# A change to a kernel

A Trainium2 kernel in raw Bass for eight cores. Each change is traced through the code before it is run; then its result is given, and at the end why.

## The inputs

From the reference program:

~~~python
kernel_name = 'mk_seq_postln_d1_jaxref_1024_9ee564'
~~~

The reference program's inputs, by name, type and shape, before any split over the cores:

~~~text
L0_attn_x: float32 [8, 2048, 1024]
L0_attn_W_DQ: float32 [1024, 256]
L0_attn_W_UQ: float32 [256, 1024]
L0_attn_W_QR: float32 [256, 512]
L0_attn_W_DKV: float32 [1024, 256]
L0_attn_W_UK: float32 [256, 1024]
L0_attn_W_UV: float32 [256, 1024]
L0_attn_W_KR: float32 [1024, 32]
L0_attn_W_O: float32 [1024, 1024]
L0_ffn_W_fc: float32 [4096, 1024]
L0_ffn_b_fc: float32 [4096]
L0_ffn_A_fc: float32 [16, 1024]
L0_ffn_B_fc: float32 [4096, 16]
L0_ffn_W_proj: float32 [1024, 4096]
L0_ffn_b_proj: float32 [1024]
L0_ffn_A_proj: float32 [16, 4096]
L0_ffn_B_proj: float32 [1024, 16]
~~~

## The kernel

This version passes the check below. Parts that the changes do not touch are left out, as marked.

~~~python
import itertools
import math
import numpy as np
import concourse.bass as bass
import concourse.mybir as mybir
from concourse.bass_utils import run_bass_kernel_spmd
F32 = mybir.dt.float32
F16 = mybir.dt.float16
BF16 = mybir.dt.bfloat16
I8 = mybir.dt.int8
AF = mybir.ActivationFunctionType
ALU = mybir.AluOpType
AXX = mybir.AxisListType.X
S = 2048
D = 1024
H = 16
DH = 64
DHR = 32
DL = 256
DQK = DH + DHR
FF = 4096
RL = 16
MAGIC = 12582912.0
ISQ = 1.0 / math.sqrt(float(DQK))
TC = 256
NTC = S // TC
HI = math.exp(80.0 * ISQ)
LO = math.exp(-80.0 * ISQ)
NPAIR = 8
def pair_units():
    units = []
    for qb in range(4):
        for kt in range(4 * qb + 1):
            units.append((qb, [kt]))
        units += [(qb, [4 * qb + 3, 4 * qb + 1]), (qb, [4 * qb + 2])]
    return units
TILES = pair_units()
NU = len(TILES)
NG = NU * NPAIR
QB_END = [sum(1 for qb, _ in TILES if qb <= b) for b in range(4)]
LAG = 5
NPT = 8
NK = 64
def parts(u):
    qb, kts = TILES[u]
    out, o = [], 0
    for kt in kts:
        qlo = max(512 * qb, 128 * kt)
        out.append((kt, qlo, 512 * qb + 512 - qlo, o))
        o += out[-1][2]
    return out
def width(u):
    return sum(n for _, _, n, _ in parts(u))
def diagonal(u):
    qb, kts = TILES[u]
    return 128 * sum(kt >= 4 * qb for kt in kts)
CLIPS = list(itertools.accumulate(
    (diagonal(g % NU) > 0) + (width(g % NU) > diagonal(g % NU)) for g in range(NG)))
SCALE_AT = NG - 26
def block_end(n):
    return NU * (n // 4) + QB_END[n % 4] - 1
LN_AT = {block_end(n) + LAG: n for n in range(4 * NPAIR)}
EXP_AT = {g + 1: n for g, n in LN_AT.items()}
NORM_AT = {g + 2: n for g, n in LN_AT.items()}
NEXT_AT = (5, 12, 18, 29)
def score_items():
    items = []
    for c in range(NPAIR):
        for u in range(NU):
            items.append(("unit", NU * c + u, 0))
            if u in NEXT_AT and c + 1 < NPAIR:
                items.append(("next", c + 1, NEXT_AT.index(u)))
            if NU * c + u == SCALE_AT + 8:
                items.append(("scale", 0, 0))
    return items
ITEMS = score_items()
def build():
    nc = bass.Bass("TRN2", target_bir_lowering=False)
    def din(name, shape):
        return nc.dram_tensor(name, list(shape), F32, kind="ExternalInput")
# ... lines 81 to 100 left out
    out = nc.dram_tensor("out", [D, S], F32, kind="ExternalOutput")
    base = (nc.sbuf_base + 63) // 64 * 64
    def at(name, shape, dtype, off):
        size = shape[1] * mybir.dt.size(dtype)
        assert off % 32 == 0 and base + off + size <= nc.sbuf_top, name
        return nc.alloc_sbuf_tensor_at(name, list(shape), dtype, offset=base + off)
    XA = at("XA", [128, 8 * S], BF16, 0)
    def xa(i, tok, n):
        c = 4096 * (tok // 512) + 512 * i + tok % 512
        return XA[:, c:c + n]
    WQR = at("WQR", [128, 4 * H * DHR], BF16, 139776)
    WUV = at("WUV", [128, 2 * D], BF16, 143872)
    WDQ = at("WDQ", [128, 8 * DL], BF16, 147968)
    WDKV = at("WDKV", [128, 8 * DL], BF16, 152064)
    WKR = at("WKR", [128, 16 * DHR], BF16, 156160)
    RC = at("RC", [128, S], BF16, 157184)
    RDm = at("RDm", [128, S], BF16, 161280)
    RT = [at("RT%d" % i, [128, 512], BF16, 165376 + 1024 * i) for i in range(2)]
    CQ = at("CQ", [128, 2 * S], BF16, 32768)
    CKV = at("CKV", [128, 2 * S], BF16, 40960)
    QRt = at("QRt", [128, 4 * S], BF16, 49152)
    WUQ = at("WUQ", [128, 2 * D], BF16, 65536)
    WUK = at("WUK", [128, 2 * D], BF16, 69632)
    KRt = at("KRt", [32, S], BF16, 193024)
    QK = [at("QK%d" % b, [128, 4 * S], BF16, 73728 + 16384 * b) for b in range(2)]
    QH = [[QK[b][:, 2048 * i:2048 * i + 2048] for i in range(2)] for b in range(2)]
    KH = [[QK[b][:, 4096 + 2048 * i:6144 + 2048 * i] for i in range(2)] for b in range(2)]
    VP = at("VP", [128, 16 * D], BF16, 106496)
    PTB = [at("PT%d" % i, [128, 1024], BF16, 139264 + 2048 * i) for i in range(NPT)]
    RD = [at("RD%d" % i, [128, 512], F32, 155648 + 2048 * i) for i in range(2)]
    STG = at("STG", [128, 4096], F32, 176640)
    WOB = at("WOB", [128, 8 * D], BF16, 193024)
    TRI = at("TRI", [128, 512], BF16, 209408)
    ONES = at("ONES", [128, 64], BF16, 176128)
    QX = [at("QX%d" % i, [128, 1024], F32, 163840 + 4096 * i) for i in range(3)]
    XR = [at("XR%d" % i, [128, 4096], F32, 32768 + 16384 * i) for i in range(3)]
    AFT = at("AFT", [128, 1024], BF16, 81920)
    APT = at("APT", [128, 1024], BF16, 83968)
    BSF = at("BSF", [128, 1024], BF16, 86016)
    BSP = at("BSP", [128, 1024], BF16, 88064)
    RTF = at("RTF", [128, 32 * D], BF16, 90112)
    RTP = [at("RTP%d" % i, [128, 4096], BF16, o) for i, o in
           enumerate([163840, 49152, 57344, 65536, 73728, 32768, 40960, 155648])]
    YB = [at("YB%d" % i, [128, 512], BF16, 155648 + 1024 * i) for i in range(2)]
    YQ = [at("YQ%d" % i, [128, 512], BF16, 157696 + 1024 * i) for i in range(2)]
    MBC = at("MBC", [128, 512], F32, 159744)
    RSC = at("RSC", [128, 512], F32, 161792)
    UPt = at("UPt", [128, TC], BF16, 172032)
    PTMP = [at("PTMP%d" % i, [128, TC], F32, 172544 + 1024 * i) for i in range(2)]
    TSQ = [at("TSQ%d" % i, [128, TC], BF16, 174592 + 512 * i) for i in range(2)]
    UO = at("UO", [128, 512], BF16, 175616)
    UZ = [at("UZ%d" % r, [128, 512], BF16, 185856 + 1024 * r) for r in range(4)]
    HH = at("HH", [128, 32 * TC], BF16, 193024)
    OST = [at("OST%d" % i, [128, TC], F32, 176640 + 1024 * i) for i in range(4)]
    OSX = [at("OSX%d" % i, [128, TC], F32, 193024 + 1024 * i) for i in range(8)]
    MB2 = at("MB2", [128, TC], F32, 180736)
    RS2 = at("RS2", [128, TC], F32, 181760)
    MXW = at("MXW", [128, 64], F32, 210432)
    MXT = at("MXT", [1, 256], F32, 159744)
    MX1 = at("MX1", [1, 64], F32, 211328)
    MXR = at("MXR", [128, 2], F32, 211584)
    SML = at("SML", [128, 16], F32, 211616)
    ONERF = at("ONERF", [1, 128], F32, 211680)
    ONEM = at("ONEM", [128, 128], BF16, 212192)
    BFCS = at("BFCS", [128, 32], F32, 212448)
    BPRS = at("BPRS", [128, 8], F32, 212576)
    MAGC = at("MAGC", [128, 1], F32, 212608)
    BIG = nc.alloc_psum_tensor("BIG", [128, 1024], F32)
    PSD = [nc.alloc_psum_tensor("PSD%d" % i, [128, 1024], F32) for i in range(2)]
    PSB = [PSD[0][:, 0:512], PSD[0][:, 512:1024], PSD[1][:, 0:512], PSD[1][:, 512:1024]] + \
        [nc.alloc_psum_tensor("PS%d" % i, [128, 512], F32) for i in (4, 5)]
    BK = [PSB[0], PSB[1], PSB[2], PSB[3], PSB[4], PSB[5], BIG[:, 0:512], BIG[:, 512:1024]]
    OB = [PSB[4], BIG[:, 0:512]]
    DB = [PSB[5], BIG[:, 512:1024]]
    UPB = [BK[0], BK[2], BK[3], BK[1], BK[4]]
    DNB = [BK[4], BK[5], BK[1]]
    sem = nc.alloc_semaphore
# ... lines 178 to 201 left out
    s_ax = sem("s_ax")
    d_x2 = [sem("d_x2_%d" % i) for i in range(4)]
    s_mxr = sem("s_mxr")
    d_mx = sem("d_mx")
    s_mx1 = sem("s_mx1")
    s_smm = sem("s_smm")
    s_sml = sem("s_sml")
    d_wo = sem("d_wo")
    s_wom = sem("s_wom")
    s_y = sem("s_y")
    d_qw = [sem("d_qw%d" % i) for i in range(7)]
    s_q1 = sem("s_q1")
    s_q1v = sem("s_q1v")
    s_q2 = sem("s_q2")
    s_yc = sem("s_yc")
    s_sq1 = sem("s_sq1")
    s_st1 = sem("s_st1")
    s_l1 = sem("s_l1")
    s_l1n = sem("s_l1n")
    s_l1r = sem("s_l1r")
    s_sub = sem("s_sub")
    s_xt = sem("s_xt")
    d_bias = sem("d_bias")
    d_ad = sem("d_ad")
    s_um = sem("s_um")
# ... lines 227 to 244 left out
    for stage, nb in (("A", 0), ("A", 1), ("B", 0), ("A", 2), ("B", 1), ("A", 3), ("B", 2), ("B", 3)):
# ... lines 246 to 251 left out
    ON_ACT = ("kv", "q", "v")
    ON_DVE = ("kr", "qr", "qs")
    acts = list(itertools.accumulate(1 if g[0] in ON_ACT else 0 for g in groups))
    dves = list(itertools.accumulate(1 if g[0] in ON_DVE else 0 for g in groups))
    def evicted(e, j):
        kind, nb, _ = groups[j]
        if kind in ON_ACT:
            e.wait_ge(s_eva, acts[j])
        elif kind in ON_DVE:
            e.wait_ge(s_evd, dves[j])
        elif kind == "pq":
            e.wait_ge(s_qcp, nb + 1)
        else:
            e.wait_ge(s_kcp, nb + 1)
    def piece(k):
        if k < 32:
            return wFCr[128 * k:128 * k + 128, :], RTF[:, 1024 * k:1024 * k + 1024], 0
        r = (k - 32) % 4
        return (wPRr[128 * (k - 32):128 * (k - 32) + 128, :],
                RTP[(k - 32) // 4][:, 1024 * r:1024 * r + 1024], 3)
    BUF = [k % 7 if k < 28 else k % 4 for k in range(NK)]
    USE = [BUF[:k + 1].count(BUF[k]) for k in range(NK)]
    def slot_of(k):
        b = BUF[k]
        return STG[:, 1024 * b:1024 * b + 1024] if b < 4 else QX[b - 4][:, :]
    def landed(e, k):
        e.wait_ge(d_qw[BUF[k]], 16 * USE[k])
    def quant_upto(dc):
        return min(NK, 53 + 3 * dc)
    def normal_of(s):
        return (s - 10) // 8, (s - 10) % 8
    def qk_of(b, i, nb):
        return QK[b][64 * i:64 * i + 64, :].rearrange("p (k h t) -> p k h t", k=2, h=2)[
            :, :, i, 512 * nb:512 * nb + 512]
    def released(e, j):
        kind, a, nb = ITEMS[j]
        if kind == "unit":
            e.wait_ge(s_exp, a + 1)
        elif kind == "next":
            e.wait_ge(s_qcp, 4 * a + nb + 1)
            e.wait_ge(s_kcp, 4 * a + nb + 1)
        else:
            e.wait_ge(s_sml, 1)
    def heads2(t, a, b):
        return t[:, 0:1024].rearrange("p (h x) -> p h x", h=2)[:, :, a:b]
    def y2(t, dc):
        return xa(dc, TC * t, TC)
    def sp(e):
        e.dma_start(BFCS[:, :], bFC[:, :]).then_inc(d_bias, 16)
# ... lines 301 to 305 left out
        def rotary(c):
            e.wait_ge(s_qro, 13 + c // 2)
            for i, lo in ((0, 64), (1, 32)):
                h = 2 * c + i
                e.dma_start(QK[c % 2][lo:lo + 32, 2048 * i:2048 * i + 2048],
                            QRt[32 * (h % 4):32 * (h % 4) + 32,
                                2048 * (h // 4):2048 * (h // 4) + 2048]).then_inc(d_qr[c % 2], 16)
# ... lines 313 to 317 left out
        e.wait_ge(s_mxr, 2)
        e.dma_start(MXT[0:1, 0:256], MXR[:, 0:2]).then_inc(d_mx, 16)
        e.wait_ge(s_ax, 64)
        for k in range(NK):
            if USE[k] > 1:
                e.wait_ge(s_q2, k - BUF[:k][::-1].index(BUF[k]))
            e.dma_start(slot_of(k), piece(k)[0]).then_inc(d_qw[BUF[k]], 16)
        for n in range(8 * NTC):
            t, dc = n // 8, n % 8
            e.wait_ge(s_o2, n + 1)
            src = OSX[dc] if t == NTC - 1 else OST[n % 4]
            e.dma_start(out[128 * dc:128 * dc + 128, TC * t:TC * t + TC],
                        src[:, 0:TC]).then_inc(d_out[n % 4], 16)
        for i in range(4):
            e.wait_ge(d_out[i], 16 * 2 * NTC)
    def pool(e):
        def load(dst, src, done):
            e.dma_start(dst, src).then_inc(done, 16)
# ... lines 336 to 350 left out
        for ci in range(64):
            mat = wFCr if ci < 32 else wPRr
            j = ci % 32
            if ci >= 4:
                e.wait_ge(s_ax, ci - 3)
            e.dma_start(STG[:, 1024 * (ci % 4):1024 * (ci % 4) + 1024],
                        mat[128 * j:128 * j + 128, :]).then_inc(d_ax[ci % 4], 16)
            if ci >= 40 and ci % 2 == 0 and ci < 56:
                ds = (ci - 40) // 2
                if ds == 0:
                    e.wait_ge(d_kr[0], 32)
                    e.wait_ge(d_kr[1], 32)
                e.dma_start(WOB[:, 1024 * ds:1024 * ds + 1024],
                            wOr[128 * ds:128 * ds + 128, :]).then_inc(d_wo, 16)
        e.wait_ge(s_kcp, 4 * NPAIR)
        e.wait_ge(s_qcp, 4 * NPAIR)
        e.wait_ge(d_qr[1], 32 * 4)
        for i in range(12):
            nb, o = i // 4, 1024 * (i % 4)
            e.wait_ge(s_qk, NU * (NPAIR - 1) + NU * i // 13)
            e.dma_start(XR[nb][:, o:o + 1024],
                        xP[:, 4096 * nb + o:4096 * nb + o + 1024]).then_inc(d_x2[nb], 16)
        for dst, src in ((AFT, aFCp), (APT, aPRp), (BSF, bFCp), (BSP, bPRp)):
            e.wait_ge(s_qk, NG - 6)
            e.dma_start(dst[:, :], src[:, :]).then_inc(d_ad, 16)
        e.wait_ge(s_xt, 8)
        for o in range(0, 4096, 1024):
            e.dma_start(XR[0][:, o:o + 1024], xP[:, 12288 + o:13312 + o]).then_inc(d_x2[3], 16)
    def pe(e):
        for k, (kind, nb, m) in enumerate(groups):
# ... lines 381 to 398 left out
            else:
# ... lines 400 to 419 left out
                for l, (lhs, rhs) in enumerate(pairs):
                    mm = e.matmul(bank[:, 0:512], lhs, rhs, start=(l == 0), stop=(l == 1))
            mm.then_inc(s_mm0, 1)
        def scores(g, slot):
            c, u = g // NU, g % NU
            for i, rows in ((0, 96), (1, 128)):
                for kt, qlo, ext, at in parts(u):
                    for hf in range(2):
                        mm = e.matmul(
                            PSD[slot][64 * hf:64 * hf + 64, 512 * i + at:512 * i + at + ext],
                            KH[c % 2][i][0:rows, 128 * kt + 64 * hf:128 * kt + 64 * hf + 64],
                            QH[c % 2][i][0:rows, qlo:qlo + ext], start=True, stop=True)
            mm.then_inc(s_qk, 1)
        def produce(c, nb, slot):
            for k, (w, x) in enumerate(((WUQ, CQ), (WUK, CKV))):
                for l in range(2):
                    for i in range(2):
                        o = D * l + 128 * c + 64 * i
                        mm = e.matmul(PSD[slot][64 * i:64 * i + 64, 512 * k:512 * k + 512],
                                      w[:, o:o + 64],
                                      x[:, 2048 * l + 512 * nb:2048 * l + 512 * nb + 512],
                                      start=(l == 0), stop=(l == 1))
            mm.then_inc(s_prd, 1)
        def attend(g):
            c, u = g // NU, g % NU
# ... lines 445 to 457 left out
            for kt, qlo, ext, at in parts(u):
                lq = qlo - 512 * qb
                for i in range(2):
                    mm = e.matmul(DB[n % 2][64 * i:64 * i + 64, lq:lq + ext], ONES[:, :],
                                  PTB[g % NPT][:, 512 * i + at:512 * i + at + ext],
                                  start=first, stop=last)
            mm.then_inc(s_pv, 1)
        e.wait_ge(s_zero, 4)
        e.wait_ge(s_ones, 1)
        e.wait_ge(s_eva, acts[-1])
        e.wait_ge(s_evd, dves[-1])
        for j, (kind, a, nb) in enumerate(ITEMS):
# ... lines 470 to 477 left out
            if kind == "unit":
                scores(a, j % 2)
                if a >= LAG and (j + 1 == len(ITEMS) or ITEMS[j + 1][0] != "next"):
                    attend(a - LAG)
            elif kind == "next":
                produce(a, nb, j % 2)
                attend(ITEMS[j - 1][1] - LAG)
            else:
                e.wait_ge(s_mx1, 16)
                e.matmul(PSD[j % 2][:, 0:6], ONERF[0:1, :], MX1[0:1, 32:38], start=True,
# ... lines 488 to 490 left out
        def sums(s):
            nb, ds = s // 8, s % 8
            bank = 4 + 2 * (nb % 2)
            if ds == 0:
                if nb < 2:
                    e.wait_ge(s_nrm, 4 * NPAIR - 1 + nb)
                elif nb >= 2:
                    e.wait_ge(s_l1, 3 * (nb - 1))
            e.wait_ge(s_yc, s + 1)
            e.matmul(BK[bank][:, 0:512], ONEM[:, :], YB[s % 2][:, :],
                     start=(ds == 0), stop=(ds == 7))
            e.wait_ge(s_sq1, s + 1)
            e.matmul(BK[bank + 1][:, 0:512], ONEM[:, :], YQ[s % 2][:, :],
                     start=(ds == 0), stop=(ds == 7)).then_inc(s_st1, 1)
        def adapt(nb):
            if nb == 0:
                e.wait_ge(d_ad, 16 * 4)
                e.wait_ge(s_l1, 9)
            e.wait_ge(s_xt, 8 * nb + 8)
            for i in range(8):
                mm = e.matmul(BK[4 if nb == 0 else 3][:, 0:512], AFT[:, 128 * i:128 * i + 128],
                              xa(i, 512 * nb, 512), start=(i == 0), stop=(i == 7))
            mm.then_inc(s_um, 1)
        e.wait_ge(d_wo, 16 * 8)
        for s in range(32):
            nb, ds = s // 8, s % 8
            if ds == 0:
                e.wait_ge(s_nrm, 4 * NPAIR - 3 + nb)
            if s >= 4:
                e.wait_ge(s_y, s - 3)
            else:
                e.wait_ge(s_exp, NG)
            for hc in range(8):
                mm = e.matmul(BK[s % 4][:, 0:512],
                              WOB[:, 1024 * ds + 128 * hc:1024 * ds + 128 * hc + 128],
                              xa(hc, 512 * nb, 512), start=(hc == 0), stop=(hc == 7))
            mm.then_inc(s_wom, 1)
            if s >= 2:
                sums(s - 2)
# ... lines 530 to 533 left out
        def statistics(t, dc):
            n = 8 * t + dc
            if dc == 0:
                if t:
                    e.wait_ge(s_l2, 3 * t)
                else:
                    e.wait_ge(s_l1, 12)
            e.wait_ge(s_y2, n + 1)
            e.matmul(BK[6][:, 0:TC], ONEM[:, :], y2(t, dc),
                     start=(dc == 0), stop=(dc == 7))
            e.wait_ge(s_sq2, n + 1)
            e.matmul(BK[7][:, 0:TC], ONEM[:, :], TSQ[n % 2][:, 0:TC],
                     start=(dc == 0), stop=(dc == 7)).then_inc(s_stm, 1)
        def up(t, oc):
            k = 32 * t + oc
            if t == 0:
                e.wait_ge(s_q2, oc + 1)
            if oc == 0:
                e.wait_ge(s_uo, 5 + 4 * (t // 2) if t else 1)
                e.wait_ge(s_xt, 8 * (t // 2) + 8)
                if t:
                    e.wait_ge(s_upt, t)
                else:
                    e.wait_ge(s_y, 32)
            if t and oc in (3, 4):
                e.wait_ge(s_pa, 8 * t - 5 + oc)
            if oc >= 5:
                e.wait_ge(s_gelu, k - 4)
            for i in range(8):
                e.matmul(UPB[oc % 5][:, 0:TC], RTF[:, 1024 * oc + 128 * i:1024 * oc + 128 * i + 128],
                         xa(i, TC * t, TC), start=(i == 0), stop=False)
            q, r, o = oc // 4, oc % 4, TC * (t % 2)
            if t:
                lhs, rhs = BSF[:, 128 * q:128 * q + 128], UZ[r][:, o:o + TC]
            else:
                rows = slice(32 * r, 32 * r + 16)
                lhs, rhs = BSF[rows, 128 * q:128 * q + 128], UO[rows, o:o + TC]
            e.matmul(UPB[oc % 5][:, 0:TC], lhs, rhs, start=False, stop=True).then_inc(s_fc, 1)
        def down(t, dc):
            n = 8 * t + dc
            if t == 0:
                e.wait_ge(s_q2, 32 + 4 * dc + 4)
            if dc >= 3:
                e.wait_ge(s_pa, n - 2)
            elif dc < 2 and t:
                e.wait_ge(s_pa, n - 1)
            for f in range(32):
# ... lines 581 to 584 left out
        def adapter(t, dc):
            e.wait_ge(s_upt, t + 1)
            e.matmul(DNB[dc % 3][:, 0:TC], BSP[:, 128 * dc:128 * dc + 128], UPt[:, 0:TC],
                     start=False, stop=True).then_inc(s_pr, 1)
        for t in range(NTC):
            for oc in range(32):
                up(t, oc)
                if t and oc == 1:
                    statistics(t - 1, 7)
            e.wait_ge(s_gelu, 32 * t + 30)
            down(t, 0)
            e.wait_ge(s_gelu, 32 * t + 32)
            for f in range(32):
                j = f % 4
                mm = e.matmul(BK[0][32 * j:32 * j + 32, 0:TC], APT[:, 32 * f:32 * f + 32],
                              HH[:, TC * f:TC * f + TC], start=(f < 4), stop=(f >= 28))
            mm.then_inc(s_upm, 1)
            down(t, 1)
            adapter(t, 0)
# ... lines 604 to 613 left out
    def act(e):
        def logarithm(n):
            e.wait_ge(s_pv, block_end(n) + 1)
            if n >= 2:
                e.wait_ge(s_nrm, n - 1)
            e.activation(RD[n % 2][:, :], DB[n % 2][:, 0:512], AF.Ln).then_inc(s_dln, 1)
        def reciprocal(n):
            e.wait_ge(s_dln, n + 1)
            e.activation(RD[n % 2][:, :], RD[n % 2][:, :], AF.Exp, scale=-1.0).then_inc(s_rd, 1)
        def deviation(nb):
            e.wait_ge(s_l1, 3 * nb + 3)
            e.activation(RSC[:, :], RSC[:, :], AF.Ln).then_inc(s_l1n, 1)
            e.wait_ge(s_l1n, nb + 1)
            e.activation(RSC[:, :], RSC[:, :], AF.Exp, scale=-0.5).then_inc(s_l1r, 1)
        for k, (kind, nb, m) in enumerate(groups):
            bank = BK[k % 8]
            if kind in ON_ACT or kind == "pq":
                e.wait_ge(s_mm0, k + 1)
            if kind in ("kv", "q"):
                dst = CKV if kind == "kv" else CQ
                e.copy(dst[:, 2048 * m + 512 * nb:2048 * m + 512 * nb + 512],
                       bank[:, 0:512]).then_inc(s_eva, 1)
            elif kind == "v":
                o = D * (4 * nb + m // 2) + 512 * (m % 2)
                e.copy(VP[:, o:o + 512], bank[:, 0:512]).then_inc(s_eva, 1)
            elif kind == "pq":
                e.copy(QH[0][0][0:64, 512 * nb:512 * nb + 512], bank[0:64, 0:512])
                e.copy(QH[0][1][64:128, 512 * nb:512 * nb + 512],
                       bank[64:128, 0:512]).then_inc(s_qcp, 1)
        for j, (kind, a, nb) in enumerate(ITEMS):
            if kind == "unit":
                ext = width(a % NU)
                e.wait_ge(s_qk, a + 1)
                if a >= NPT:
                    e.wait_ge(s_pv, a - NPT + 1)
                e.activation(heads2(PTB[a % NPT], 0, ext), heads2(PSD[j % 2], 0, ext), AF.Exp,
                             scale=ISQ).then_inc(s_exp, 1)
                if a in LN_AT:
                    logarithm(LN_AT[a])
                if a in EXP_AT:
                    reciprocal(EXP_AT[a])
            elif kind == "next":
                e.wait_ge(s_prd, 4 * a + nb - 3)
                e.copy(qk_of(a % 2, 0, nb), PSD[j % 2][0:64, 0:1024].rearrange(
                    "p (k t) -> p k t", k=2)).then_inc(s_qcp, 1)
        logarithm(4 * NPAIR - 1)
        reciprocal(4 * NPAIR - 1)
        e.wait_ge(s_sml, 1)
        for s in range(32):
            nb, ds = s // 8, s % 8
            if s >= 7:
                sl = slot_of(s)
                landed(e, s)
                e.activation(sl, sl, AF.Identity, bias=MAGC[:, 0:1],
                             scale=SML[:, 0:1]).then_inc(s_q1, 1)
            y = XR[nb % 3][:, 512 * ds:512 * ds + 512]
            e.wait_ge(s_y, s + 1)
            if s == 0:
                e.wait_ge(s_nrm, 4 * NPAIR)
            if s >= 2:
                e.wait_ge(s_st1, s - 1)
            e.copy(YB[s % 2][:, :], y).then_inc(s_yc, 1)
            e.activation(YQ[s % 2][:, :], y, AF.Square).then_inc(s_sq1, 1)
            if s in (9, 17, 25):
                deviation(nb - 1)
        deviation(3)
        def deviations(t):
            e.wait_ge(s_l2, 3 * t + 3)
            e.activation(RS2[:, :], RS2[:, :], AF.Ln).then_inc(s_ln, 1)
            e.wait_ge(s_ln, t + 1)
            e.activation(RS2[:, :], RS2[:, :], AF.Exp, scale=-0.5).then_inc(s_rs, 1)
        e.wait_ge(d_bias, 32)
        for t in range(NTC):
            for oc in range(32):
                k = 32 * t + oc
                e.wait_ge(s_fc, k + 1)
                if t:
                    e.wait_ge(s_pr, 8 * t)
                e.activation(HH[:, TC * oc:TC * oc + TC], UPB[oc % 5][:, 0:TC], AF.Gelu,
                             bias=BFCS[:, oc:oc + 1], scale=SML[:, 2:3]).then_inc(s_gelu, 1)
            if t:
                deviations(t - 1)
            for dc in range(8):
# ... lines 697 to 700 left out
                e.activation(PTMP[n % 2][:, 0:TC], DNB[dc % 3][:, 0:TC],
                             AF.Identity, bias=BPRS[:, dc:dc + 1],
                             scale=SML[:, 5:6]).then_inc(s_pa, 1)
                e.wait_ge(s_y2, n + 1)
                if n >= 2:
# ... lines 706 to 709 left out
    def dve(e):
        def round_piece(k):
            landed(e, k)
            e.tensor_scalar(slot_of(k), slot_of(k), SML[:, 0:1] if k < 32 else SML[:, 3:4], MAGIC,
                            ALU.mult, ALU.add).then_inc(s_q1v, 1)
        def integers(k):
            if 7 <= k < 32:
                e.wait_ge(s_q1, k - 6)
            else:
                e.wait_ge(s_q1v, k + 1 if k < 7 else k - 24)
            e.tensor_scalar(piece(k)[1], slot_of(k), MAGIC, None,
                            ALU.subtract).then_inc(s_q2, 1)
        def quant_step(k):
            if 32 <= k < NK:
                round_piece(k)
            if k:
                integers(k - 1)
        e.memset(ONES[:, :], 1.0).then_inc(s_ones, 1)
        for b in range(2):
            e.memset(QK[b][0:32, 2048:4096], 0.0).then_inc(s_zero, 1)
            e.memset(QK[b][0:32, 6144:8192], 0.0).then_inc(s_zero, 1)
        e.memset(MAGC[:, :], MAGIC)
        e.memset(ONEM[:, :], 1.0 / 1024.0)
        e.memset(ONERF[0:1, :], 1.0)
# ... lines 734 to 741 left out
        for k, (kind, nb, m) in enumerate(groups):
            bank = BK[k % 8]
            tok = slice(512 * nb, 512 * nb + 512)
            if kind in ON_DVE or kind == "pk":
                e.wait_ge(s_mm0, k + 1)
            if kind == "kr":
# ... lines 748 to 751 left out
                keys += 1
                e.tensor_mul(RT[0][0:32, :], bank[0:32, 0:512], RC[0:32, tok])
                e.tensor_mul(RT[1][0:32, :], bank[32:64, 0:512], RDm[32:64, tok]).then_inc(s_evd, 1)
                e.wait_ge(s_evd, dves[k])
                e.tensor_add(KRt[0:32, tok], RT[0][0:32, :], RT[1][0:32, :]).then_inc(s_kro, 1)
            elif kind == "qr":
                e.wait_ge(s_kro, keys)
                if queries:
                    e.wait_ge(s_qro, queries)
                queries += 1
                e.tensor_mul(RT[0][:, :], bank[:, 0:512], RC[:, tok]).then_inc(s_evd, 1)
            elif kind == "qs":
                e.tensor_mul(RT[1][:, :], bank[:, 0:512], RDm[:, tok]).then_inc(s_evd, 1)
                e.wait_ge(s_evd, dves[k])
                e.tensor_add(QRt[:, 2048 * m:2048 * m + 2048][:, tok], RT[0][:, :],
                             RT[1][:, :]).then_inc(s_qro, 1)
            elif kind == "pk":
                e.tensor_copy(KH[0][0][0:64, tok], bank[0:64, 0:512])
                e.tensor_copy(KH[0][1][64:128, tok], bank[64:128, 0:512]).then_inc(s_kcp, 1)
        def absmax(ci):
            e.wait_ge(d_ax[ci % 4], 16 * (ci // 4 + 1))
            e.tensor_reduce(MXW[:, ci:ci + 1], STG[:, 1024 * (ci % 4):1024 * (ci % 4) + 1024],
                            AXX, ALU.max, apply_absolute_value=True).then_inc(s_ax, 1)
        def normalise(n):
            c, qb = n // 4, n % 4
            e.wait_ge(s_rd, n + 1)
            e.tensor_mul(xa(c, 512 * qb, 512), OB[n % 2][:, 0:512], RD[n % 2][:, :]).then_inc(s_nrm, 1)
        def scale(m):
            c = 8 * m
            n = 8 * m
# ... lines 782 to 790 left out
            e.tensor_scalar(MX1[0:1, c + 2:c + 3], MX1[0:1, c + 2:c + 3], -1.0, 2.0, ALU.mult,
                            ALU.add).then_inc(s_mx1, 1)
            e.wait_ge(s_mx1, n + 4)
            e.tensor_mul(MX1[0:1, c + 1:c + 2], MX1[0:1, c + 1:c + 2],
                         MX1[0:1, c + 2:c + 3]).then_inc(s_mx1, 1)
            e.wait_ge(s_mx1, n + 5)
            for j, (src, f) in enumerate(((c + 1, 127.0), (c + 1, 254.0), (c, 1.0 / 127.0))):
                e.tensor_scalar(MX1[0:1, 32 + 3 * m + j:33 + 3 * m + j], MX1[0:1, src:src + 1], f,
                                None, ALU.mult).then_inc(s_mx1, 1)
        def moments(nb):
            bank = 4 + 2 * (nb % 2)
            e.wait_ge(s_st1, 8 * nb + 8)
            e.tensor_copy(MBC[:, :], BK[bank][:, 0:512]).then_inc(s_l1, 1)
            e.wait_ge(s_l1, 3 * nb + 1)
            e.wait_ge(s_xt, 8 * nb)
            e.tensor_mul(RSC[:, :], MBC[:, :], MBC[:, :]).then_inc(s_l1, 1)
            e.wait_ge(s_l1, 3 * nb + 2)
            e.scalar_tensor_tensor(RSC[:, :], BK[bank + 1][:, 0:512], 1e-5, RSC[:, :], ALU.add,
                                   ALU.subtract).then_inc(s_l1, 1)
        def factor(nb):
            e.wait_ge(s_um, nb + 1)
            if nb == 0:
                e.tensor_scalar(UO[:, :], BK[4][:, 0:512], SML[:, 1:2], None,
                                ALU.mult).then_inc(s_uo, 1)
            else:
                for r in range(4):
                    rows = slice(32 * r, 32 * r + 32)
                    e.tensor_scalar(UZ[r][rows, :], BK[3][rows, 0:512], SML[rows, 1:2], None,
                                    ALU.mult).then_inc(s_uo, 1)
        e.wait_ge(d_w["tri"], 16)
        for j, (kind, g, _) in enumerate(ITEMS):
            if j + 1 < len(ITEMS):
                then, c, nb = ITEMS[j + 1]
                if then == "next":
                    e.wait_ge(s_prd, 4 * c + nb - 3)
                    e.tensor_copy(qk_of(c % 2, 1, nb), PSD[(j + 1) % 2][64:128, 0:1024].rearrange(
                        "p (k t) -> p k t", k=2)).then_inc(s_kcp, 1)
                elif then == "scale":
                    e.wait_ge(s_smm, 1)
                    e.tensor_copy(SML[:, 0:6], PSD[(j + 1) % 2][:, 0:6]).then_inc(s_sml, 1)
            if kind != "unit":
                continue
# ... lines 833 to 838 left out
            if lo:
                e.scalar_tensor_tensor(heads2(pt, 0, lo), heads2(pt, 0, lo), LO,
                                       TRI[:, 0:2 * lo].rearrange("p (h x) -> p h x", h=2),
                                       ALU.max, ALU.min).then_inc(s_clip, 1)
            if ext > lo:
                e.tensor_scalar(heads2(pt, lo, ext), heads2(pt, lo, ext), HI, LO, ALU.min,
                                ALU.max).then_inc(s_clip, 1)
            if g % 4 == 1 and g < 256:
# ... lines 847 to 852 left out
            if g in (SCALE_AT, SCALE_AT + 4):
                scale((g - SCALE_AT) // 4)
            if SCALE_AT + 12 <= g and g % 2 == 0:
                if g == SCALE_AT + 12:
                    e.wait_ge(s_sml, 1)
                round_piece((g - SCALE_AT - 12) // 2)
        normalise(4 * NPAIR - 1)
        for s in range(42):
            nb, ds = s // 8, s % 8
            if s < 32:
                y = XR[nb % 3][:, 512 * ds:512 * ds + 512]
                if ds == 0:
                    e.wait_ge(d_x2[nb], 16 * 4)
                e.wait_ge(s_wom, s + 1)
                e.tensor_add(y, BK[s % 4][:, 0:512], y).then_inc(s_y, 1)
            mb, md = normal_of(s)
            if 0 <= mb < 4:
                y = XR[mb % 3][:, 512 * md:512 * md + 512]
                if md == 0:
                    e.wait_ge(s_l1r, mb + 1)
                e.tensor_sub(y, y, MBC[:, :]).then_inc(s_sub, 1)
            if s == 0:
                e.wait_ge(s_pv, NG)
            quant_step(s)
            if 0 <= mb < 4:
                e.wait_ge(s_sub, 8 * mb + md + 1)
                e.tensor_mul(xa(md, 512 * mb, 512), y, RSC[:, :]).then_inc(s_xt, 1)
            if s in (9, 17, 25, 33):
                moments(nb - 1)
            if s == 31:
                factor(0)
        def centre(t, dc):
            n = 8 * t + dc
            if t < NTC - 1:
                if n >= 4:
                    e.wait_ge(d_out[n % 4], 16 * (n // 4))
                o = OST[n % 4]
            else:
                o = OSX[dc]
            e.tensor_sub(o[:, 0:TC], y2(t, dc), MB2[:, :]).then_inc(s_o1, 1)
        def divide(t, dc):
            n = 8 * t + dc
            if dc == 0:
                e.wait_ge(s_rs, t + 1)
            e.wait_ge(s_o1, n + 1)
            o = OST[n % 4] if t < NTC - 1 else OSX[dc]
            e.tensor_mul(o[:, 0:TC], o[:, 0:TC], RS2[:, :]).then_inc(s_o2, 1)
        kq = 42
        for t in range(NTC):
            if t == 0:
                while kq <= quant_upto(-1):
                    quant_step(kq)
                    kq += 1
            e.wait_ge(s_upm, t + 1)
            if t:
                e.wait_ge(s_pr, 8 * t)
            e.tensor_scalar(UPt[:, 0:TC], BK[0][:, 0:TC], SML[:, 4:5], None,
                            ALU.mult).then_inc(s_upt, 1)
            for dc in range(8):
                n = 8 * t + dc
                if t == 0:
                    while kq <= quant_upto(dc):
                        quant_step(kq)
                        kq += 1
                e.wait_ge(s_pa, n + 1)
                if t and dc == 0:
# ... lines 919 to 926 left out
                if dc == 5 and t == 0:
# ... lines 928 to 930 left out
                    for r in range(4):
                        rows = slice(32 * r, 32 * r + 32)
                        e.tensor_copy(UZ[r][rows, :], UO[rows, :]).then_inc(s_uo, 1)
            if t:
                divide(t - 1, 7)
                e.wait_ge(s_o2, 8 * t)
            e.wait_ge(s_stm, 8 * t + 8)
            e.tensor_copy(MB2[:, :], BK[6][:, 0:TC]).then_inc(s_l2, 1)
            e.wait_ge(s_l2, 3 * t + 1)
            e.tensor_mul(RS2[:, :], MB2[:, :], MB2[:, :]).then_inc(s_l2, 1)
            e.wait_ge(s_l2, 3 * t + 2)
            e.scalar_tensor_tensor(RS2[:, :], BK[7][:, 0:TC], 1e-5, RS2[:, :], ALU.add,
                                   ALU.subtract).then_inc(s_l2, 1)
        for dc in range(8):
            centre(NTC - 1, dc)
        for dc in range(8):
            divide(NTC - 1, dc)
    with nc.Block("main") as blk:
# ... lines 949 to 952 left out
        blk.gpsimd(pool)
    return nc
_HOST_CACHE = {}
def _host_constants():
# ... lines 957 to 969 left out
    tri = np.tile(tri, (1, 4))
# ... lines 971 to 979 left out
    def beside(a):
        a = f32(a)
        return f32(a.reshape(-1, 128, a.shape[1]).transpose(1, 0, 2).reshape(128, -1))
# ... lines 983 to 1025 left out
~~~

## The check

Each version is built for the chip and then run in the instruction-level simulator with its race detector on. The run must end, and the outputs must be finite and agree with the reference within bounds. A version can fail by a data race, a semaphore race, a deadlock, NaN or inf, wrong values, a read of memory that it has not written, or a refusal by the build. The simulator fills memory that was never written with NaN and refuses most reads of bytes that still belong to an earlier tile.

## Change 1, to the kernel above

~~~diff
--- before.py
+++ after.py
@@ -143,8 +143,7 @@
            enumerate([163840, 49152, 57344, 65536, 73728, 32768, 40960, 155648])]
     YB = [at("YB%d" % i, [128, 512], BF16, 155648 + 1024 * i) for i in range(2)]
     YQ = [at("YQ%d" % i, [128, 512], BF16, 157696 + 1024 * i) for i in range(2)]
-    MBC = at("MBC", [128, 512], F32, 159744)
-    RSC = at("RSC", [128, 512], F32, 161792)
+    RSC = [at("RSC%d" % i, [128, 512], F32, 159744 + 2048 * i) for i in range(2)]
     UPt = at("UPt", [128, TC], BF16, 172032)
     PTMP = [at("PTMP%d" % i, [128, TC], F32, 172544 + 1024 * i) for i in range(2)]
     TSQ = [at("TSQ%d" % i, [128, TC], BF16, 174592 + 512 * i) for i in range(2)]
@@ -209,7 +208,7 @@
     d_wo = sem("d_wo")
     s_wom = sem("s_wom")
     s_y = sem("s_y")
-    d_qw = [sem("d_qw%d" % i) for i in range(7)]
+    d_qw = [sem("d_qw%d" % i) for i in range(15)]
     s_q1 = sem("s_q1")
     s_q1v = sem("s_q1v")
     s_q2 = sem("s_q2")
@@ -217,6 +216,7 @@
     s_sq1 = sem("s_sq1")
     s_st1 = sem("s_st1")
     s_l1 = sem("s_l1")
+    s_l1c = sem("s_l1c")
     s_l1n = sem("s_l1n")
     s_l1r = sem("s_l1r")
     s_sub = sem("s_sub")
@@ -269,17 +269,24 @@
         r = (k - 32) % 4
         return (wPRr[128 * (k - 32):128 * (k - 32) + 128, :],
                 RTP[(k - 32) // 4][:, 1024 * r:1024 * r + 1024], 3)
-    BUF = [k % 7 if k < 28 else k % 4 for k in range(NK)]
+    BUF = [k % 7 for k in range(32)] + [7, 8, 9, 10, 0, 1, 2, 3, 11, 12, 13, 14] + \
+        [k % 4 for k in range(44, NK)]
     USE = [BUF[:k + 1].count(BUF[k]) for k in range(NK)]
+    ON_SCALAR = range(7, 38)
     def slot_of(k):
         b = BUF[k]
-        return STG[:, 1024 * b:1024 * b + 1024] if b < 4 else QX[b - 4][:, :]
+        if b < 4:
+            return STG[:, 1024 * b:1024 * b + 1024]
+        if b < 7:
+            return QX[b - 4][:, :]
+        return XR[1 + (b - 7) // 4][:, 1024 * ((b - 7) % 4):1024 * ((b - 7) % 4) + 1024]
     def landed(e, k):
         e.wait_ge(d_qw[BUF[k]], 16 * USE[k])
     def quant_upto(dc):
-        return min(NK, 53 + 3 * dc)
+        return min(NK, 56 + 3 * dc)
     def normal_of(s):
-        return (s - 10) // 8, (s - 10) % 8
+        md = {3: [0], 4: [1], 5: [2], 6: [3], 7: [4, 5], 0: [6, 7]}.get(s % 8, [])
+        return (s - 9) // 8, md if s >= 11 else []
     def qk_of(b, i, nb):
         return QK[b][64 * i:64 * i + 64, :].rearrange("p (k h t) -> p k h t", k=2, h=2)[
             :, :, i, 512 * nb:512 * nb + 512]
@@ -321,6 +328,8 @@
         for k in range(NK):
             if USE[k] > 1:
                 e.wait_ge(s_q2, k - BUF[:k][::-1].index(BUF[k]))
+            if BUF[k] in (7, 11):
+                e.wait_ge(s_xt, 16 if BUF[k] == 7 else 24)
             e.dma_start(slot_of(k), piece(k)[0]).then_inc(d_qw[BUF[k]], 16)
         for n in range(8 * NTC):
             t, dc = n // 8, n % 8
@@ -494,8 +503,8 @@
             if ds == 0:
                 if nb < 2:
                     e.wait_ge(s_nrm, 4 * NPAIR - 1 + nb)
-                elif nb >= 2:
-                    e.wait_ge(s_l1, 3 * (nb - 1))
+                else:
+                    e.wait_ge(s_sub, 8 * (nb - 1))
             e.wait_ge(s_yc, s + 1)
             e.matmul(BK[bank][:, 0:512], ONEM[:, :], YB[s % 2][:, :],
                      start=(ds == 0), stop=(ds == 7))
@@ -505,10 +514,10 @@
         def adapt(nb):
             if nb == 0:
                 e.wait_ge(d_ad, 16 * 4)
-                e.wait_ge(s_l1, 9)
+                e.wait_ge(s_l1, 6)
             e.wait_ge(s_xt, 8 * nb + 8)
             for i in range(8):
-                mm = e.matmul(BK[4 if nb == 0 else 3][:, 0:512], AFT[:, 128 * i:128 * i + 128],
+                mm = e.matmul(BK[5 if nb == 0 else 3][:, 0:512], AFT[:, 128 * i:128 * i + 128],
                               xa(i, 512 * nb, 512), start=(i == 0), stop=(i == 7))
             mm.then_inc(s_um, 1)
         e.wait_ge(d_wo, 16 * 8)
@@ -537,7 +546,7 @@
                 if t:
                     e.wait_ge(s_l2, 3 * t)
                 else:
-                    e.wait_ge(s_l1, 12)
+                    e.wait_ge(s_sub, 32)
             e.wait_ge(s_y2, n + 1)
             e.matmul(BK[6][:, 0:TC], ONEM[:, :], y2(t, dc),
                      start=(dc == 0), stop=(dc == 7))
@@ -557,6 +566,8 @@
                     e.wait_ge(s_y, 32)
             if t and oc in (3, 4):
                 e.wait_ge(s_pa, 8 * t - 5 + oc)
+            elif oc == 4:
+                e.wait_ge(s_sub, 24)
             if oc >= 5:
                 e.wait_ge(s_gelu, k - 4)
             for i in range(8):
@@ -621,10 +632,11 @@
             e.wait_ge(s_dln, n + 1)
             e.activation(RD[n % 2][:, :], RD[n % 2][:, :], AF.Exp, scale=-1.0).then_inc(s_rd, 1)
         def deviation(nb):
-            e.wait_ge(s_l1, 3 * nb + 3)
-            e.activation(RSC[:, :], RSC[:, :], AF.Ln).then_inc(s_l1n, 1)
+            rsc = RSC[nb % 2]
+            e.wait_ge(s_l1, 2 * nb + 2)
+            e.activation(rsc[:, :], rsc[:, :], AF.Ln).then_inc(s_l1n, 1)
             e.wait_ge(s_l1n, nb + 1)
-            e.activation(RSC[:, :], RSC[:, :], AF.Exp, scale=-0.5).then_inc(s_l1r, 1)
+            e.activation(rsc[:, :], rsc[:, :], AF.Exp, scale=-0.5).then_inc(s_l1r, 1)
         for k, (kind, nb, m) in enumerate(groups):
             bank = BK[k % 8]
             if kind in ON_ACT or kind == "pq":
@@ -658,14 +670,16 @@
                     "p (k t) -> p k t", k=2)).then_inc(s_qcp, 1)
         logarithm(4 * NPAIR - 1)
         reciprocal(4 * NPAIR - 1)
+        def round_piece(k):
+            sl = slot_of(k)
+            landed(e, k)
+            e.activation(sl, sl, AF.Identity, bias=MAGC[:, 0:1],
+                         scale=SML[:, 0:1] if k < 32 else SML[:, 3:4]).then_inc(s_q1, 1)
         e.wait_ge(s_sml, 1)
         for s in range(32):
             nb, ds = s // 8, s % 8
-            if s >= 7:
-                sl = slot_of(s)
-                landed(e, s)
-                e.activation(sl, sl, AF.Identity, bias=MAGC[:, 0:1],
-                             scale=SML[:, 0:1]).then_inc(s_q1, 1)
+            if s in (10, 18, 26):
+                deviation((s - 10) // 8)
             y = XR[nb % 3][:, 512 * ds:512 * ds + 512]
             e.wait_ge(s_y, s + 1)
             if s == 0:
@@ -674,9 +688,11 @@
                 e.wait_ge(s_st1, s - 1)
             e.copy(YB[s % 2][:, :], y).then_inc(s_yc, 1)
             e.activation(YQ[s % 2][:, :], y, AF.Square).then_inc(s_sq1, 1)
-            if s in (9, 17, 25):
-                deviation(nb - 1)
+            if s >= 3:
+                round_piece(s + 4)
         deviation(3)
+        round_piece(36)
+        round_piece(37)
         def deviations(t):
             e.wait_ge(s_l2, 3 * t + 3)
             e.activation(RS2[:, :], RS2[:, :], AF.Ln).then_inc(s_ln, 1)
@@ -713,17 +729,16 @@
             e.tensor_scalar(slot_of(k), slot_of(k), SML[:, 0:1] if k < 32 else SML[:, 3:4], MAGIC,
                             ALU.mult, ALU.add).then_inc(s_q1v, 1)
         def integers(k):
-            if 7 <= k < 32:
+            if k in ON_SCALAR:
                 e.wait_ge(s_q1, k - 6)
             else:
-                e.wait_ge(s_q1v, k + 1 if k < 7 else k - 24)
+                e.wait_ge(s_q1v, k + 1 if k < 7 else k - 30)
             e.tensor_scalar(piece(k)[1], slot_of(k), MAGIC, None,
                             ALU.subtract).then_inc(s_q2, 1)
         def quant_step(k):
-            if 32 <= k < NK:
+            if k < NK:
                 round_piece(k)
-            if k:
-                integers(k - 1)
+            integers(k - 1)
         e.memset(ONES[:, :], 1.0).then_inc(s_ones, 1)
         for b in range(2):
             e.memset(QK[b][0:32, 2048:4096], 0.0).then_inc(s_zero, 1)
@@ -798,19 +813,29 @@
                 e.tensor_scalar(MX1[0:1, 32 + 3 * m + j:33 + 3 * m + j], MX1[0:1, src:src + 1], f,
                                 None, ALU.mult).then_inc(s_mx1, 1)
         def moments(nb):
-            bank = 4 + 2 * (nb % 2)
+            bank, rsc = 4 + 2 * (nb % 2), RSC[nb % 2]
             e.wait_ge(s_st1, 8 * nb + 8)
-            e.tensor_copy(MBC[:, :], BK[bank][:, 0:512]).then_inc(s_l1, 1)
-            e.wait_ge(s_l1, 3 * nb + 1)
-            e.wait_ge(s_xt, 8 * nb)
-            e.tensor_mul(RSC[:, :], MBC[:, :], MBC[:, :]).then_inc(s_l1, 1)
-            e.wait_ge(s_l1, 3 * nb + 2)
-            e.scalar_tensor_tensor(RSC[:, :], BK[bank + 1][:, 0:512], 1e-5, RSC[:, :], ALU.add,
+            if nb >= 2:
+                e.wait_ge(s_xt, 8 * nb - 8)
+            e.tensor_copy(rsc[:, :], BK[bank][:, 0:512]).then_inc(s_l1c, 1)
+            e.wait_ge(s_l1c, nb + 1)
+            e.tensor_mul(rsc[:, :], BK[bank][:, 0:512], rsc[:, :]).then_inc(s_l1, 1)
+            e.wait_ge(s_l1, 2 * nb + 1)
+            e.scalar_tensor_tensor(rsc[:, :], BK[bank + 1][:, 0:512], 1e-5, rsc[:, :], ALU.add,
                                    ALU.subtract).then_inc(s_l1, 1)
+        def centred(nb, md):
+            y = XR[nb % 3][:, 512 * md:512 * md + 512]
+            if md == 0:
+                e.wait_ge(s_l1r, nb + 1)
+            e.tensor_sub(y, y, BK[4 + 2 * (nb % 2)][:, 0:512]).then_inc(s_sub, 1)
+        def normal(nb, md):
+            y = XR[nb % 3][:, 512 * md:512 * md + 512]
+            e.wait_ge(s_sub, 8 * nb + md + 1)
+            e.tensor_mul(xa(md, 512 * nb, 512), y, RSC[nb % 2][:, :]).then_inc(s_xt, 1)
         def factor(nb):
             e.wait_ge(s_um, nb + 1)
             if nb == 0:
-                e.tensor_scalar(UO[:, :], BK[4][:, 0:512], SML[:, 1:2], None,
+                e.tensor_scalar(UO[:, :], BK[5][:, 0:512], SML[:, 1:2], None,
                                 ALU.mult).then_inc(s_uo, 1)
             else:
                 for r in range(4):
@@ -857,30 +882,39 @@
                     e.wait_ge(s_sml, 1)
                 round_piece((g - SCALE_AT - 12) // 2)
         normalise(4 * NPAIR - 1)
-        for s in range(42):
+        for s in range(32):
             nb, ds = s // 8, s % 8
-            if s < 32:
-                y = XR[nb % 3][:, 512 * ds:512 * ds + 512]
-                if ds == 0:
-                    e.wait_ge(d_x2[nb], 16 * 4)
-                e.wait_ge(s_wom, s + 1)
-                e.tensor_add(y, BK[s % 4][:, 0:512], y).then_inc(s_y, 1)
-            mb, md = normal_of(s)
-            if 0 <= mb < 4:
-                y = XR[mb % 3][:, 512 * md:512 * md + 512]
-                if md == 0:
-                    e.wait_ge(s_l1r, mb + 1)
-                e.tensor_sub(y, y, MBC[:, :]).then_inc(s_sub, 1)
+            y = XR[nb % 3][:, 512 * ds:512 * ds + 512]
+            if ds == 0:
+                e.wait_ge(d_x2[nb], 16 * 4)
+            e.wait_ge(s_wom, s + 1)
+            e.tensor_add(y, BK[s % 4][:, 0:512], y).then_inc(s_y, 1)
+            mb, mds = normal_of(s)
+            for md in mds:
+                centred(mb, md)
             if s == 0:
                 e.wait_ge(s_pv, NG)
-            quant_step(s)
-            if 0 <= mb < 4:
-                e.wait_ge(s_sub, 8 * mb + md + 1)
-                e.tensor_mul(xa(md, 512 * mb, 512), y, RSC[:, :]).then_inc(s_xt, 1)
-            if s in (9, 17, 25, 33):
-                moments(nb - 1)
+            if s < 3:
+                for k in ((0, 1, 2), (3, 4), (5, 6))[s]:
+                    integers(k)
+            elif s >= 4:
+                integers(s + 3)
+            for md in mds:
+                normal(mb, md)
+            if s in (9, 17, 25):
+                moments((s - 9) // 8)
             if s == 31:
                 factor(0)
+        integers(35)
+        moments(3)
+        integers(36)
+        for k in range(38, 45):
+            quant_step(k)
+        for md in range(0, 8, 2):
+            centred(3, md)
+            centred(3, md + 1)
+            normal(3, md)
+            normal(3, md + 1)
         def centre(t, dc):
             n = 8 * t + dc
             if t < NTC - 1:
@@ -897,7 +931,7 @@
             e.wait_ge(s_o1, n + 1)
             o = OST[n % 4] if t < NTC - 1 else OSX[dc]
             e.tensor_mul(o[:, 0:TC], o[:, 0:TC], RS2[:, :]).then_inc(s_o2, 1)
-        kq = 42
+        kq = 45
         for t in range(NTC):
             if t == 0:
                 while kq <= quant_upto(-1):
~~~

### Trace

1. Hunks in order.
 - `MBC` goes; `RSC` becomes two fp32 tiles at 159744 and 161792, the same 4096 bytes.
 - `d_qw` grows to 15 semaphores; `s_l1c` is new.
 - `BUF`, `slot_of`: slots 7-10 lie in `XR[1]`, 11-14 in `XR[2]`. `ON_SCALAR` is pieces 7-37.
 - `quant_upto` starts at 56; `normal_of` returns a list of `md`.
 - SP: waits on `s_xt` 16 and 24 before slots 7 and 11.
 - PE: `sums` for nb>=2 waits on `s_sub`; `adapt(0)` uses `BK[5]` after `s_l1` 6; `statistics(0,0)` waits `s_sub` 32; `up(0,4)` waits `s_sub` 24.
 - ACT: `deviation` uses `RSC[nb % 2]` at s=10, 18, 26; `round_piece(s + 4)` from s=3, then 36 and 37.
 - DVE: `integers`/`quant_step` renumbered; `moments`, `centred`, `normal`, `factor(0)` rewritten; the main loop shrinks from `range(42)` to `range(32)` with a new tail; `kq` starts at 45.

2. Slots. `BUF` has 32 + 12 + 20 = 64 entries. Pieces 28-31 use slots 0-3, 32-35 use 7-10, 36-39 use 0-3, 40-43 use 11-14. For k=36 the last use of slot 0 is k=28, so SP waits `s_q2` 29, which is `integers(28)`. For k=44 the last use is 36, giving `s_q2` 37. Each reuse follows the read it must follow.

3. Do the outputs land on unread slots? Pieces 36-39 go to `RTP[1]` at 49152, over slots 7 and 8, whose pieces 32 and 33 DVE has read earlier. Pieces 40-43 go to 57344, over slots 9 and 10 (34, 35). Pieces 44-47 go to 65536, over slots 11 and 12 (40, 41); 48-51 go over 13 and 14. Integers run in increasing k on VectorE, and between each such read and write stands one of DVE's own waits: on `s_l1c` in `moments(3)` for pieces 32-35, on `s_q1v` for pieces 40 on. Nothing unread is overwritten.

4. Rounding counts. ACT rounds 7 through 35 in its loop (s=3..31), then 36 and 37; `integers(k)` waits `s_q1` k - 6, so 37 needs 31 and 31 increments exist. DVE rounds 0-6 in the attention loop and 38 on in `quant_step`; `s_q1v` for 38 is 8. Both numberings agree.

5. Moments. `moments(0)` copies `BK[4]` into `RSC[0]`, waits `s_l1c` 1, multiplies one PSUM and one SBUF input, waits `s_l1` 1, then subtracts. The Trainium skill's PSUM page allows VectorE at most one PSUM tensor input, and each of these instructions, `centred` included, has one. `deviation(nb)` waits `2 * nb + 2`, the second increment of its block. Legal and ordered.

6. The mean now stays in its bank until `centred` ends. Could PE restart it early? `sums` for nb=2 (bank 4) waits `s_sub` 8, for nb=3 (bank 6) `s_sub` 16: all of block 0 and of block 1. `adapt(0)` writes `BK[5]`, last read by `moments(2)`; `s_l1` 6 covers that. No bank conflict shows here.

7. `XR[1]` and SP. Piece 32 waits `s_xt` 16, both `normal` passes of blocks 0 and 1. Those follow `s_l1r` 2, hence `s_st1` 16, hence ACT's copies and squares of block 1. The load cannot overtake a reader.

8. Does the new loop perform all eight `md` for each block? By `md = {3: [0], 4: [1], 5: [2], 6: [3], 7: [4, 5], 0: [6, 7]}` and `(s - 9) // 8`:
 - s=11..15 gives block 0, md 0-5; s=16 gives (16 - 9)//8 = 0, md 6, 7.
 - s=19..23 gives block 1, md 0-5; s=24 gives 15//8 = 1, md 6, 7.
 - s=27 gives block 2 md 0, 28 md 1, 29 md 2, 30 md 3, 31 md 4 and 5. Block 2's md 6 and 7 belong to s=32.
 The loop is `for s in range(32)`, so s=32 never runs.

9. Does the tail supply them? It reads `integers(35)`, `moments(3)`, `integers(36)`, `for k in range(38, 45): quant_step(k)`, then `centred(3, md)` and `normal(3, md)`. No call has block 2. The hunk prints the whole region, and `centred` and `normal` are new names called nowhere else in the printed change. After the loop `s_sub` and `s_xt` both stand at 8 + 8 + 6 = 22.

10. Follow the counters. `integers(35)` needs piece 35, loaded after `s_xt` 16: it runs. `moments(3)` waits `s_st1` 32 and `s_xt` 16. `sums` for block 3 needed only `s_sub` 16, so this passes. ACT runs `deviation(3)`, then rounds 36 and 37. `integers(36)`, `quant_step(38)` and `quant_step(39)` have their data in STG slots 0-3.

11. SP reaches k=40: `BUF[40]` is 11, and the code issues `e.wait_ge(s_xt, 16 if BUF[k] == 7 else 24)`, so it waits for 24. The value is 22. DVE meanwhile enters `quant_step(40)`, whose `round_piece(40)` does `landed(e, 40)`, a wait on `d_qw[11]` reaching 16. That load sits behind SP's wait. DVE's next `s_xt` increments come from `normal(3, ...)`, after `quant_step(44)` in program order. SP waits on DVE and DVE on SP.

12. Could another engine raise `s_xt`? Only `normal` increments it in the printed code. Even past this point, `normal(3, 0)` waits `s_sub` 25 with `centred(3, 0)` and `centred(3, 1)` bringing 22 to 24, which is short by one, so a second stop lies behind the first. `up(0, 4)` wanting `s_sub` 24 would also stall.

13. Could a race be met before the stop? `RSC[nb % 2]` is rewritten by `moments(2)` after `s_xt` 8, all of block 0's normals. `UO` at 175616 overlies QX2, whose last piece 27 was read by `integers(27)` at s=24, before `factor(0)` at s=31. The pool reload of `XR[0]` still waits `s_xt` 8. Partly left out: PE's lines after `sums(s - 2)`, where `adapt` is called; their order does not change the DVE count.

14. Weighing. Slots, counts, operands and banks close. The one fault is that `centred` and `normal` for block 2, md 6 and 7, are lost with s=32. It is certain on every schedule: `s_xt` halts at 22 while SP needs 24. The forecast is a hang, with SP held at piece 40 and DVE at `landed(40)`.

Verdict before the run: it deadlocks (chance of passing: 3 in 100).

### Result

The version deadlocked.

~~~text
DeadlockException: Deadlock detected!
simulate(): machine quiescent with 5 timeline(s) still parked — deadlock:
  Core 0: DVE waits for SP, SP waits for DVE.
  Core 0: DVE is stuck at I-1825 (EventSemaphore, just before kernel.py:729): d_qw11 (Sem167) is 0 and must be >= 16. SP I-249 (DMACopy, kernel.py:333) would add 16, but comes 1 instruction after I-248, where SP is stuck.
  Core 0: SP is stuck at I-248 (EventSemaphore, just before kernel.py:333): s_xt (Sem182) is 22 and must be >= 24. DVE I-1849 (TensorTensor, kernel.py:834) would add 1, but comes 24 instructions after I-1825, where DVE is stuck; 7 more instructions would add to it.
  Core 0: PL is stuck at I-15087 (EventSemaphore, just after kernel.py:387): barrier_Pool_Activation_PE_DVE_SP_gather (Sem96) is 0 and must be >= 4. ACT I-15078 (Drain, just after kernel.py:700) would add 1, but comes 1141 instructions after I-3832, where ACT is stuck; 3 more instructions would add to it.
  Core 0: ACT is stuck at I-3832 (EventSemaphore, just before kernel.py:708): s_fc (Sem188) is 4 and must be >= 5. PE I-9525 (Matmult, kernel.py:582) would add 1, but comes 9 instructions after I-9516, where PE is stuck; 251 more instructions would add to it.
  Core 0: PE is stuck at I-9516 (EventSemaphore, just before kernel.py:574): s_sub (Sem181) is 22 and must be >= 24. DVE I-1846 (TensorTensor, kernel.py:830) would add 1, but comes 21 instructions after I-1825, where DVE is stuck; 7 more instructions would add to it.
~~~

## Trying a fix

Steps 8 and 9 found it, and step 11 its wait cycle: `s_xt` 22 against SP's 24 and `d_qw11` 0 against DVE's 16; step 12 has PE's `s_sub` 22 against 24. The patch supplies block 2's md 6 and 7 around `integers(35)`, `centred` before it and `normal` after it, hence before `quant_step(40)`.

~~~diff
--- before.py
+++ after.py
@@ -906,5 +906,9 @@
             if s == 31:
                 factor(0)
+        for md in (6, 7):
+            centred(2, md)
         integers(35)
+        for md in (6, 7):
+            normal(2, md)
         moments(3)
         integers(36)
~~~

The four calls bring `s_sub` and `s_xt` to 24, so SP can load slot 11 and PE can take `BK[4]`. Block 3 then numbers 25 to 32 on both counters. `BK[4]` and `RSC[0]` still hold block 2's values, and XR[2] is not reloaded before 24. The later pieces' slots and the totals close on paper; the risk is a second fault in phases never yet reached, partly in left-out lines. Chance of passing: 91 in 100.

The patched version passed the check.

The check passed, which confirms that the lost pair was the only fault stopping this run; no second one showed in the phases behind it. The patched version was not run on a chip. It cures the fault and keeps `range(32)`; the only waits it adds are those inside `normal(2, 6)` and `normal(2, 7)`, on `s_sub` 23 and 24, which the two `centred` calls before them satisfy. Block 2's last pair now has no loop step to share. Blocks 0 and 1 get theirs at s = 16 and 24, and block 3 in the tail, so no other place needs mending.

## Why change 1 failed

The rule is in the code: `e.wait_ge` passes only at the full count, and DVE and SP each issue in program order, so an increment that stands behind the waiter's own wait cannot release it. In the first kernel `range(42)` gave every `md` of all four blocks a trip, and SP's load loop had no `s_xt` wait. A chip should hang too, since the only printed instructions that would raise `s_xt` further come after DVE's own wait.

The trace in hindsight. Step 8 decided it, by listing which `md` each trip takes and finding s = 32 missing; steps 9 to 11 closed the cycle. Step 12's second stops come from the same omission: the PE wait is in the message, the `normal(3, 0)` wait at 25 was never reached in the failing run, and the patched version supplies the counts for both.

Step 1 says "`quant_upto` starts at 56"; its first call, `quant_upto(-1)`, gives 53, with no bearing on the verdict. Step 13 left the place of `adapt` open, as its calls are in left-out lines. The patched version passed with the slot and bank reuse of steps 2, 3 and 6 unchanged.

To carry over. When a software-pipelined loop is shortened and its stage schedule changed, list the trips that each block's items fall on, including those past the new last trip, and check for every new wait that enough increments can be issued without passing that wait. A total is not enough: here 30 increments of `s_xt` were in the program, but only 22 came before the stop, and SP needed 24.
